# A change to a kernel

A Trainium2 kernel in raw Bass. Each change is traced through the code before it is run; then its result is given, and at the end why.

## The inputs

From the reference program:

~~~python
kernel_name = 'mk_gnn_resnorm_d2_gnn_r64_693cf9'
~~~

The reference program's inputs, by name, type and shape:

~~~text
x: float32 [100000, 64]
src: int32 [50000]
dst: int32 [50000]
edge_type_64: int32 [50000]
edge_weight1: float32 [50000, 1]
L0_gnn_W1l: float32 [64, 64]
L0_gnn_b1l: float32 [64]
L0_gnn_W1r: float32 [64, 64]
L0_gnn_g1: float32 [64]
L0_gnn_beta1: float32 [64]
L0_gnn_W2l: float32 [64, 64]
L0_gnn_b2l: float32 [64]
L0_gnn_W2r: float32 [64, 64]
L0_gnn_g2: float32 [64]
L0_gnn_beta2: float32 [64]
L1_gnn_basis: float32 [64, 64, 64]
L1_gnn_comp: float32 [64, 64]
L1_gnn_bias: float32 [64]
L1_gnn_res_w: float32 [64, 64]
L1_gnn_res_b: float32 [64]
L1_gnn_gamma: float32 [64]
L1_gnn_beta: float32 [64]
~~~

## The kernel

This version passes the check below. Parts that the changes do not touch are left out, as marked.

~~~python
import concourse.bass as bass
from concourse import mybir
from contextlib import ExitStack
N = 100000
E = 50000
D = 64
R = 64
B = 64
EPS = 1e-5
P = 128
TILES = -(-E // (8 * P)) * 8
LAST_TILE = E // P
LAST_ROWS = E - LAST_TILE * P
BLOCKS = 4
TB = TILES // BLOCKS
SUPERS = TILES // 8
HALF = P // 2
RTILES = -(-(E // HALF + R) // 16) * 8
HB = -(-2 * RTILES // P)
RSUPERS = RTILES // 8
RTB = RTILES // BLOCKS
J = 16
CH = P * J
# ... lines 24 to 29 stand in the diff
assert TROWS >= DUMP + 2 * P
fp32 = mybir.dt.float32
bf16 = mybir.dt.bfloat16
i32 = mybir.dt.int32
ALU = mybir.AluOpType
ACT = mybir.ActivationFunctionType
AX = mybir.AxisListType
ds = bass.ds
VECS = ["b1", "g1", "be1", "b2", "g2", "be2", "bias", "res_b", "gamma", "beta"]
class Scope:
    def __init__(self, nc, tag):
        self.nc, self.tag, self.stack, self.sems = nc, tag, ExitStack(), []
    def sb(self, name, shape, dt=fp32):
        return self.stack.enter_context(self.nc.sbuf_tensor(f"{self.tag}_{name}", shape, dt))
    def ps(self, name, shape, dt=fp32):
        return self.stack.enter_context(self.nc.psum_tensor(f"{self.tag}_{name}", shape, dt))
    def sem(self, name):
        self.sems.append(self.nc.alloc_semaphore(f"{self.tag}_{name}"))
        return self.sems[-1]
    def block(self):
        return self.stack.enter_context(self.nc.Block())
    def __enter__(self):
        return self
    def __exit__(self, *error):
        self.stack.close()
        if self.sems:
            self.nc.clear_and_free_semaphores(self.sems)
            self.nc.all_engine_barrier()
        return False
def tile_rows(tensor, first, count, partitions=P, each=J):
    return tensor[ds(first, count), :].rearrange("(p j) d -> p (j d)", j=each)
def bc(ap, shape, axis):
    return ap.unsqueeze(axis).to_broadcast(shape)
class Chain:
    def __init__(self, eng, sem):
        self.eng, self.sem, self.n = eng, sem, 0
    def __call__(self, ins):
        self.n += 1
        ins.then_inc(self.sem, 1)
        self.eng.wait_ge(self.sem, self.n)
class Persistent:
    def __init__(self, s):
        self.ident = s.sb("ident", [P, P])
        self.onesf = s.sb("onesf", [P, P])
        self.onesb = s.sb("onesb", [P, P], bf16)
        self.before = s.sb("before", [P, 2, 2 * P])
# ... lines 76 to 84 left out
        self.wst1 = s.sb("wst1", [P, D])
        self.wst2 = s.sb("wst2", [P, D])
        self.wblk = s.sb("wblk", [P, 4, P])
        self.gcols = s.sb("gcols", [P, 4])
# ... lines 89 to 95 stand in the diff
        self.dcol2 = s.sb("dcol2", [P, RTILES])
        self.ddump2 = s.sb("ddump2", [P, RTILES])
        self.wcol2 = s.sb("wcol2", [P, RTILES])
        self.wrow = s.sb("wrow", [1, RTILES], i32)
    def vec(self, name):
        return self.vecs[:, VECS.index(name), :]
# ... lines 102 to 106 left out
def setup_phase(nc, g, sort, io, dr, t1_filled):
    s = Scope(nc, "su")
    with s:
# ... lines 110 to 116 left out
        wrel = s.sb("wrel", [R, D * D])
# ... lines 118 to 131 left out
        htype = s.sb("htype", [P, HB])
# ... lines 133 to 150 left out
        stored = s.sem("stored")
# ... lines 152 to 157 left out
        def _(sp):
            sp.wait_ge(rows_padded, 4)
            full = 3 * TB * P
# ... lines 161 to 214 left out
        def _(pe):
# ... lines 216 to 238 left out
            for b in range(SUPERS):
                last = nc.tensor.matmul(ps_count[:, :, :], g.onesb[:, :], sort.onehot[:, 8 * b:8 * b + 8, :],
# ... lines 241 to 253 left out
        def _(dve):
            step = Chain(dve, dve_steps)
# ... lines 256 to 270 left out
            nc.vector.tensor_scalar(cent[:, :], g.ident[0:D, 0:D], -1.0 / D, None, ALU.add).then_inc(centering_made, 1)
            for h in range(2):
                half = slice(h * D, (h + 1) * D)
# ... lines 274 to 284 left out
            for q in range(4):
                t = slice(q * TB, (q + 1) * TB)
                nc.vector.tensor_tensor(sort.onehot[:, t, :], bc(g.iota_rel[:, :], [P, TB, R], 1),
                                        bc(tcol[:, t], [P, TB, R], 2), ALU.is_equal).then_inc(onehot_made, 1)
# ... lines 289 to 300 left out
            nc.vector.tensor_copy(g.biases[:, :, :], bc(g.vec("bias"), [P, J, D], 1))
# ... lines 302 to 304 left out
            step(nc.vector.tensor_scalar(halves_i[:, :], count_i[:, :], 6, None, ALU.arith_shift_right))
            step(nc.vector.tensor_scalar(halves_f[:, :], halves_i[:, :], 1.0, None, ALU.max))
            step(nc.vector.tensor_tensor_scan(hend[:, :], g.onesf[:, 0:R], halves_f[:, :], 0.0, ALU.mult, ALU.add))
            step(nc.vector.tensor_tensor(sort.base[:, :], hend[:, :], halves_f[:, :], ALU.subtract))
            step(nc.vector.tensor_scalar(sort.base[:, :], sort.base[:, :], float(HALF), None, ALU.mult))
            step(nc.vector.tensor_tensor(cmp[:, :, :], bc(g.iota_half[:, :], [P, HB, R], 2),
                                         bc(hend[:, :], [P, HB, R], 1), ALU.is_ge))
            step(nc.vector.tensor_reduce(htype[:, :], cmp[:, :, :], AX.X, ALU.add))
# ... lines 313 to 320 stand in the diff
        XD = 0 if relation else D
        xg = s.sb("xg", [P, 4, 2, D + 2 * XD])
        xb = s.sb("xb", [P, 2, 2, P]) if relation else None
        gidx = s.sb("gidx", [P, 4, 2], i32)
# ... lines 325 to 335 left out
        lf = s.sb("lf", [P, J * D])
# ... lines 337 to 348 left out
        ps_t = s.ps("ps_t", [P, 512])
# ... lines 350 to 367 left out
        turned = s.sem("turned")
# ... lines 369 to 371 left out
        lin_stored = s.sem("lin_stored")
        filled = s.sem("filled")
        ranked, rank_used, summed, masked = s.sem("ranked"), s.sem("rank_used"), s.sem("summed"), s.sem("masked")
        placed, last_steps = s.sem("placed"), s.sem("last_steps")
        xr_loaded, xc_summed, xc_meaned = s.sem("xr_loaded"), s.sem("xc_summed"), s.sem("xc_meaned")
        xc_scaled, xc_ready, xc_stored = s.sem("xc_scaled"), s.sem("xc_ready"), s.sem("xc_stored")
# ... lines 378 to 384 stand in the diff
                if b - a == 1:
                    body(a, a)
                else:
                    with eng.Fori(a, b) as c:
                        body(c, a)
        def parts(at):
            return 0 if not 0 <= at < CHUNKS else PLAST if at == CHUNKS - 1 else P
# ... lines 392 to 394 left out
        def _(sp):
# ... lines 396 to 400 left out
            def load_weights(grp, q, old):
# ... lines 402 to 406 left out
                for i in range(2):
                    sp.dma_start(wslot[:, q, i, :], wrel[ds(rows[i], 2 * D), :]).then_inc(w_loaded[q], 16)
# ... lines 409 to 412 left out
            def body(c, at):
                for q in range(4):
# ... lines 415 to 418 left out
                    if q == 1 and fill is not None and parts(at):
                        sp.dma_start(tile_rows(fill[0], c * CH, CH), fill[1]).then_inc(filled, 16)
            over_supers(sp, body)
            if fill is not None:
                sp.wait_ge(filled, 16 * CHUNKS)
        @block.gpsimd
        def _(pool):
            def gather(c, q, used):
# ... lines 427 to 432 left out
                pool.sem_inc(pool_tick, 1)
# ... lines 434 to 439 left out
            if table_filled is not None:
                pool.wait_ge(table_filled, 16 * CHUNKS)
# ... lines 442 to 461 left out
        def _(dve):
# ... lines 463 to 468 left out
            def select(c, q, used):
# ... lines 470 to 480 left out
                for i in range(2):
                    col = ds(2 * grp + i, 1)
                    last = nc.vector.scalar_tensor_tensor(dup[:, q, i, :], drow[:, q, :], dcol[:, col],
                                                          g.before[:, i, :], ALU.is_equal, ALU.mult)
                last.then_inc(select_ready, 1)
            def place(c, h):
# ... lines 487 to 490 left out
                nc.vector.tensor_tensor(work[:, :, :], ps_r[:, 0:4, :], bc(sort.base[:, :], [P, 4, R], 1),
                                        ALU.add).then_inc(summed, 1)
                dve.wait_ge(summed, b + 1)
                nc.vector.tensor_tensor(sort.base[:, :], sort.base[:, :], ps_r[:, 4, :],
                                        ALU.add).then_inc(rank_used, 1)
                nc.vector.tensor_tensor(work[:, :, :], work[:, :, :], sort.onehot[:, ds(4 * b, 4), :],
                                        ALU.mult).then_inc(masked, 1)
                dve.wait_ge(masked, b + 1)
                nc.vector.tensor_reduce(sort.pos[:, ds(4 * b, 4)], work[:, :, :], AX.X, ALU.add).then_inc(placed, 1)
            def add_other(c, at):
# ... lines 501 to 505 left out
                nc.vector.tensor_tensor(xs[0:n, :], xr[0:n, :], xf[0:n, :, :].rearrange("p a b -> p (a b)"),
                                        ALU.add).then_inc(xc_summed, 1)
            def means(c, at):
                n = parts(at)
                dve.wait_ge(xc_summed, c + 1)
                nc.vector.tensor_reduce(xmean[0:n, :], xs[0:n, :].rearrange("p (j d) -> p j d", d=D), AX.X,
                                        ALU.add).then_inc(xc_meaned, 1)
                dve.wait_ge(xc_meaned, c + 1)
                nc.vector.tensor_scalar(xmean[0:n, :], xmean[0:n, :], 1.0 / D, None, ALU.mult).then_inc(xc_scaled, 1)
            def subtract_means(c, at):
# ... lines 516 to 518 left out
                nc.vector.tensor_tensor(x3, x3, bc(xmean[0:n, :], [n, J, D], 2), ALU.subtract).then_inc(xc_ready, 1)
# ... lines 520 to 522 left out
            def body(c, at):
                for q in range(4):
# ... lines 525 to 535 left out
                    nc.vector.scalar_tensor_tensor(first[:, q, :], ps_d[:, :], 1.0,
                                                   ddump[:, cols], ALU.min, ALU.mult).then_inc(dups_read, 1)
# ... lines 538 to 540 left out
                    nc.vector.tensor_tensor(sidx[:, q, :], first[:, q, :], dcol[:, cols],
                                            ALU.add).then_inc(sidx_ready, 1)
                    if sort and q in (1, 3):
                        place(c, q // 2)
                    if x0 is not None and q == 0 and parts(at - 1):
                        subtract_means(c - 1, at - 1)
                    if x0 is not None and q == 2 and parts(at):
                        add_other(c, at)
                    if x0 is not None and q == 3 and parts(at):
                        means(c, at)
# ... lines 551 to 560 stand in the diff
            if x0 is not None:
                subtract_means(CHUNKS - 1, CHUNKS - 1)
            if sort:
                dve.wait_ge(placed, 2 * SUPERS)
                step = Chain(dve, last_steps)
                step(nc.vector.tensor_copy(pos_i[:, :], sort.pos[:, :]))
                step(nc.vector.tensor_scalar(tile_i[:, :], pos_i[:, :], 7, None, ALU.arith_shift_right))
# ... lines 568 to 571 left out
        def _(pe):
            def rank(c, h):
# ... lines 574 to 581 left out
                for k in range(4):
                    last = nc.tensor.matmul(ps_r[:, 4, :], g.onesb[:, :], sort.onehot[:, ds(4 * b + k, 1), :],
                                            start=(k == 0), stop=(k == 3))
                last.then_inc(ranked, 1)
            def body(c, at):
                for q in range(4):
# ... lines 588 to 594 left out
                    for j in range(2):
                        for i in range(2):
                            last = nc.tensor.matmul(ps_d[:, j:j + 1],
                                                    dup[:, q, i, j * P:(j + 1) * P], g.onesb[:, 0:1],
                                                    start=(i == 0), stop=(i == 1))
                    last.then_inc(dups_counted, 1)
# ... lines 601 to 614 left out
                    for i in range(2):
                        last = nc.tensor.matmul(ps_z[a][:, i if relation else 0, :],
# ... lines 617 to 619 left out
                    last.then_inc(z_ready, 1)
                    n = parts(at)
                    if n and q < 2:
# ... lines 623 to 626 left out
                        for k in range(4):
                            last = nc.tensor.transpose(ps_t[:, k * n:(k + 1) * n], xf[0:n, 4 * q + k, :],
                                                       g.ident[0:n, 0:n])
                        last.then_inc(turned, 1)
                    if n and q >= 2:
# ... lines 632 to 635 left out
                        for k in range(4):
                            last = nc.tensor.matmul(ps_l[0:n, k * P:(k + 1) * P], xt[:, h, k * n:(k + 1) * n],
                                                    wblk, start=True, stop=True)
                        last.then_inc(lin_ready, 1)
# ... lines 640 to 642 left out
                    for j in range(2):
                        for i in range(Z):
                            last = nc.tensor.matmul(ps_o[a][:, j * width:j * width + D],
# ... lines 646 to 648 left out
                    last.then_inc(out_ready, 1)
            over_supers(pe, body)
        @block.scalar
        def _(act):
            def spread_rows(c, q, old):
# ... lines 654 to 658 left out
                for h in range(2):
                    rows = slice(h * HALF, (h + 1) * HALF)
                    last = nc.scalar.copy(xb[rows, a, :, h * D:(h + 1) * D], xg[rows, q, :, :])
                last.then_inc(spread, 1)
# ... lines 663 to 665 left out
            def load_other(c, at):
                act.dma_start(xr[0:parts(at), :], chunk(x0, c, at)).then_inc(xr_loaded, 16)
            def store_sums(c, at):
                act.dma_start(chunk(xc_out, c, at), xs[0:parts(at), :]).then_inc(xc_stored, 16)
# ... lines 670 to 674 left out
            def body(c, at):
                for q in range(4):
# ... lines 677 to 684 left out
                    nc.scalar.copy(zs[:, a, :, :], ps_z[a][:, :, :]).then_inc(z_copied, 1)
                    n = parts(at)
                    if n and q < 2:
                        act.wait_ge(turned, 2 * c + q + 1)
                        if at > 0:
                            act.wait_ge(lin_ready, 2 * c + q - 1)
                        nc.scalar.copy(xt[:, q, 0:4 * n], ps_t[:, 0:4 * n]).then_inc(turned_copied, 1)
                    act.wait_ge(out_ready, grp + 1)
                    if at > 0:
# ... lines 694 to 700 stand in the diff
                        act.wait_ge(xc_ready, c)
                        store_sums(c - 1, at - 1)
                    if q == 2 and parts(at + 1):
                        if x0 is not None:
                            act.wait_ge(xc_summed, c + 1)
                        act.wait_ge(turned, 2 * c + 2)
                        load_rows(c + 1, at + 1)
                    if q == 3 and x0 is not None and parts(at + 1):
                        act.wait_ge(xc_summed, c + 1)
                        load_other(c + 1, at + 1)
            over_supers(act, body)
# ... lines 712 to 739 stand in the diff
    def __init__(self, nc, g, s, table, first_tile):
        self.nc, self.g, self.table, self.first_tile = nc, g, table, first_tile
        self.idx = s.sb("rec_idx", [P, DEEP, 4], i32)
        self.val = s.sb("rec_val", [P, DEEP, 4, 4])
# ... lines 744 to 749 left out
    def stage(self, eng):
        def run(c, j, n, age):
            if age >= DEEP:
                eng.wait_ge(self.landed[j], self.done(c, j))
            cols = ds(4 * c + self.first_tile, 4)
            self.nc.vector.tensor_copy(self.idx[:, j, :], self.g.posidx[:, cols])
            self.nc.vector.tensor_copy(self.val[:, j, :, :], self.g.rec[:, cols, :]).then_inc(self.staged, 1)
        return run
    def done(self, c, j):
        return 64 * ((c - j) // DEEP) if isinstance(c, int) else 16 * (c - j)
    def scatter(self, pool):
        def run(c, j, n, age):
            pool.wait_ge(self.staged, c + 1)
            pool.sem_inc(self.tick, 1)
# ... lines 764 to 775 left out
def norm_phase1(nc, g, table, lin, h_out, recs):
    s = Scope(nc, "n1")
    with s:
        W = J * (D + 1)
        tin = s.sb("tin", [P, DEEP, W])
        rin = s.sb("rin", [P, DEEP, J * D])
        a = s.sb("a", [P, DEEP, J * D])
        sq = s.sb("sq", [P, 2, J * D])
# ... lines 784 to 787 left out
        ps_t = [s.ps(f"ps_t{k}", [P, J // 2, P]) for k in range(2)]
# ... lines 789 to 791 left out
        stored = [s.sem(f"stored{j}") for j in range(DEEP)]
        d1, inverted, divided, summed = s.sem("deg_max"), s.sem("inverted"), s.sem("divided"), s.sem("summed")
        squared, reduced, rooted = s.sem("squared"), s.sem("reduced"), s.sem("rooted")
        rsigma, scaled = s.sem("rsigma"), s.sem("scaled")
        turned, clipped, back, h_ready = s.sem("turned"), s.sem("clipped"), s.sem("back"), s.sem("h_ready")
        block = s.block()
        @block.sync
        def _(sp):
            def load(c, j, n, age):
                if age >= DEEP:
                    sp.wait_ge(summed, c - DEEP + 1)
                sp.dma_start(tin[0:n, j, :], tile_rows(table, c * CH, n * J)).then_inc(loaded[j], 16)
                sp.dma_start(rin[0:n, j, :], tile_rows(lin, c * CH, n * J)).then_inc(loaded[j], 16)
            def store(c, j, n, age):
                sp.wait_ge(h_ready, c + 1)
                sp.dma_start(tile_rows(h_out, c * CH, n * J), out[0:n, j, :]).then_inc(stored[j], 16)
# ... lines 808 to 828 left out
            def variance(c, j, n, age):
                dve.wait_ge(squared, c + 1)
                nc.vector.tensor_reduce(var[0:n, j, :], wide(sq[:, j % 2, :], n), AX.X, ALU.add).then_inc(reduced, 1)
            def invert_root(c, j, n, age):
                dve.wait_ge(rooted, c + 1)
                nc.vector.reciprocal(var[0:n, j, :], var[0:n, j, :]).then_inc(rsigma, 1)
            def scale(c, j, n, age):
                dve.wait_ge(rsigma, c + 1)
                a3 = wide(a[:, j, :], n)
                nc.vector.tensor_tensor(a3, a3, bc(var[0:n, j, :], [n, J, D], 2), ALU.mult).then_inc(scaled, 1)
# ... lines 839 to 860 left out
            def square(c, j, n, age):
                act.wait_ge(summed, c + 1)
                if age >= 2:
                    act.wait_ge(reduced, c - 1)
                nc.scalar.activation(sq[0:n, j % 2, :], a[0:n, j, :], ACT.Square).then_inc(squared, 1)
# ... lines 866 to 869 left out
            def clip(c, j, n, age):
                act.wait_ge(turned, c + 1)
                if age >= 2:
                    act.wait_ge(back, c - 1)
                nc.scalar.activation(ht[:, j % 2, :, 0:n], ps_t[j % 2][:, :, 0:n], ACT.Relu, bias=g.gcols[:, 1:2],
                                     scale=g.gcols[:, 0:1]).then_inc(clipped, 1)
# ... lines 876 to 886 left out
def full(c, j, each):
    return each * ((c - j) // DEEP + 1) if isinstance(c, int) else each // DEEP * (c - j) + each
def norm_phase2(nc, g, table, lin, xc, x1_out, recs):
    s = Scope(nc, "n2")
    with s:
        W = J * D
        tin = s.sb("tin", [P, DEEP, W])
        rin = s.sb("rin", [P, DEEP, W])
        xin = s.sb("xin", [P, DEEP, W])
        a = s.sb("a", [P, DEEP, W])
        sq = s.sb("sq", [P, 2, W])
# ... lines 898 to 902 left out
        ps_t = [s.ps(f"ps_t{k}", [P, J // 2, P]) for k in range(2)]
# ... lines 904 to 906 left out
        x_loaded = [s.sem(f"x_loaded{j}") for j in range(DEEP)]
        stored = [s.sem(f"stored{j}") for j in range(DEEP)]
        divided, summed, squared, reduced = s.sem("divided"), s.sem("summed"), s.sem("squared"), s.sem("reduced")
        rooted, rsigma, scaled = s.sem("rooted"), s.sem("rsigma"), s.sem("scaled")
        turned, clipped, back, joined = s.sem("turned"), s.sem("clipped"), s.sem("back"), s.sem("joined")
# ... lines 912 to 916 left out
            def load(c, j, n, age):
                if age >= DEEP:
                    sp.wait_ge(summed, c - DEEP + 1)
                sp.dma_start(tin[0:n, j, :], tile_rows(table, c * CH, n * J)).then_inc(loaded[j], 16)
                sp.dma_start(rin[0:n, j, :], tile_rows(lin, c * CH, n * J)).then_inc(loaded[j], 16)
# ... lines 922 to 925 left out
            def store(c, j, n, age):
                sp.wait_ge(out_ready, c + 1)
                sp.dma_start(tile_rows(x1_out, c * CH, n * J), out[0:n, j, :]).then_inc(stored[j], 16)
# ... lines 929 to 946 left out
            def variance(c, j, n, age):
                dve.wait_ge(squared, c + 1)
                nc.vector.tensor_reduce(var[0:n, j, :], wide(sq[:, j % 2, :], n), AX.X, ALU.add).then_inc(reduced, 1)
            def invert_root(c, j, n, age):
                dve.wait_ge(rooted, c + 1)
                nc.vector.reciprocal(var[0:n, j, :], var[0:n, j, :]).then_inc(rsigma, 1)
            def scale(c, j, n, age):
                dve.wait_ge(rsigma, c + 1)
                a3 = wide(a[:, j, :], n)
                nc.vector.tensor_tensor(a3, a3, bc(var[0:n, j, :], [n, J, D], 2), ALU.mult).then_inc(scaled, 1)
            def join(c, j, n, age):
                dve.wait_ge(back, c + 1)
                dve.wait_ge(x_loaded[j], full(c, j, 16))
                if age >= DEEP:
                    dve.wait_ge(stored[j], full(c, j, 16) - 16)
                nc.vector.tensor_tensor(out[0:n, j, :].rearrange("p (k b) -> p k b", b=P), ps_h[j % 2][0:n, :, :],
                                        xin[0:n, j, :].rearrange("p (k b) -> p k b", b=P),
                                        ALU.add).then_inc(joined, 1)
# ... lines 965 to 978 left out
        def _(pe):
            def turn(c, j, n, age):
# ... lines 981 to 983 left out
                for k in range(J // 2):
                    last = nc.tensor.transpose(ps_t[j % 2][:, k, 0:n], a[0:n, j, k * P:(k + 1) * P],
                                               g.ident[0:n, 0:n])
                last.then_inc(turned, 1)
            def turn_back(c, j, n, age):
# ... lines 989 to 991 left out
                for k in range(J // 2):
                    last = nc.tensor.matmul(ps_h[j % 2][0:n, k, :], ht[:, j % 2, k, 0:n], g.wblk[:, 3, :],
# ... lines 994 to 997 left out
        def _(act):
            def square(c, j, n, age):
                act.wait_ge(summed, c + 1)
                if age >= 2:
                    act.wait_ge(reduced, c - 1)
                nc.scalar.activation(sq[0:n, j % 2, :], a[0:n, j, :], ACT.Square).then_inc(squared, 1)
            def root(c, j, n, age):
                act.wait_ge(reduced, c + 1)
                nc.scalar.activation(var[0:n, j, :], var[0:n, j, :], ACT.Sqrt, bias=g.eps[0:n, :],
                                     scale=1.0 / D).then_inc(rooted, 1)
            def clip(c, j, n, age):
                act.wait_ge(turned, c + 1)
                if age >= 2:
                    act.wait_ge(back, c - 1)
                nc.scalar.activation(ht[:, j % 2, :, 0:n], ps_t[j % 2][:, :, 0:n], ACT.Relu, bias=g.gcols[:, 3:4],
                                     scale=g.gcols[:, 2:3]).then_inc(clipped, 1)
            def square2(c, j, n, age):
                act.wait_ge(joined, c + 1)
                if age >= 2:
                    act.wait_ge(reduced2, c - 1)
                nc.scalar.activation(sq2[0:n, j % 2, :], out[0:n, j, :], ACT.Square).then_inc(squared2, 1)
            def root2(c, j, n, age):
                act.wait_ge(reduced2, c + 1)
                nc.scalar.activation(var2[0:n, j, :], var2[0:n, j, :], ACT.Sqrt, bias=g.eps[0:n, :],
                                     scale=1.0 / D).then_inc(rooted2, 1)
            over_chunks(act, [(root2, 5), (root, 2), (clip, 3), (square, 1), (square2, 4)])
def reload_phase(nc, g, recs, dst2, type_rows):
    s = Scope(nc, "re")
    with s:
        rec = s.sb("rec", [P, RTILES, 4])
        htype = s.sb("htype", [1, RTILES, 2], i32)
        rows = s.sb("rows", [RTB, BLOCKS, P])
        ps_rows = s.ps("ps_rows", [RTB, BLOCKS, P])
        types_loaded = s.sem("types_loaded")
        loaded, turned, copied, stored = s.sem("loaded"), s.sem("turned"), s.sem("copied"), s.sem("stored")
        steps = s.sem("steps")
        block = s.block()
        @block.sync
        def _(sp):
            sp.dma_start(rec[:, :, :].rearrange("p t f -> p (t f)"),
                         recs.rearrange("(p t) f -> p (t f)", p=P)).then_inc(loaded, 16)
            sp.dma_start(htype[:, :, :].rearrange("p t h -> p (t h)"),
                         type_rows[0:2 * RTILES].unsqueeze(0)).then_inc(types_loaded, 16)
            sp.wait_ge(copied, 1)
            sp.dma_start(dst2.rearrange("(b r p) -> r b p", b=BLOCKS, p=P), rows[:, :, :]).then_inc(stored, 16)
            sp.wait_ge(stored, 16)
        @block.vector
        def _(dve):
            dve.wait_ge(loaded, 16)
            nc.vector.tensor_copy(g.dcol2[:, :], rec[:, :, 1]).then_inc(steps, 1)
            nc.vector.tensor_copy(g.srcidx2[:, :], rec[:, :, 0])
            nc.vector.tensor_copy(g.wcol2[:, :], rec[:, :, 2])
            dve.wait_ge(types_loaded, 16)
            nc.vector.tensor_copy(g.wrow[:, :], htype[:, :, 0]).then_inc(steps, 1)
            dve.wait_ge(steps, 2)
            nc.vector.tensor_tensor(g.wrow[:, :], g.wrow[:, :], htype[:, :, 1], ALU.add)
            dve.wait_ge(steps, 1)
            nc.vector.tensor_tensor(g.ddump2[:, :].rearrange("p (g j) -> p g j", j=2),
                                    bc(g.dumpcol[:, :], [P, RTILES // 2, 2], 1),
                                    g.dcol2[:, :].rearrange("p (g j) -> p g j", j=2), ALU.subtract)
        @block.tensor
        def _(pe):
            pe.wait_ge(steps, 1)
            for b in range(BLOCKS):
                last = nc.tensor.transpose(ps_rows[:, b, :], g.dcol2[:, b * RTB:(b + 1) * RTB], g.ident[:, :])
            last.then_inc(turned, 1)
        @block.scalar
# ... lines 1065 to 1071 stand in the diff
        tin = s.sb("tin", [P, DEEP, W])
        rin = s.sb("rin", [P, DEEP, W])
        y = s.sb("y", [P, DEEP, W])
        sq = s.sb("sq", [P, DEEP, W])
        acc = s.sb("acc", [P, W])
        acc2 = s.sb("acc2", [P, W])
        both = s.sb("both", [P, 2, D])
# ... lines 1079 to 1144 stand in the diff
            nc.vector.tensor_reduce(both[:, 0, :], acc[:, :].rearrange("p (j d) -> p d j", d=D), AX.X, ALU.add)
            nc.vector.tensor_reduce(both[:, 1, :], acc2[:, :].rearrange("p (j d) -> p d j", d=D), AX.X,
                                    ALU.add).then_inc(folded, 1)
            dve.wait_ge(totalled, 1)
            step(nc.vector.tensor_scalar(mean[:, :], ps_sum[:, 0, :], 1.0 / N, None, ALU.mult))
            step(nc.vector.tensor_tensor(m2[:, :], mean[:, :], mean[:, :], ALU.mult))
            nc.vector.scalar_tensor_tensor(var[:, :], ps_sum[:, 1, :], 1.0 / N, m2[:, :], ALU.mult,
                                           ALU.subtract).then_inc(var_ready, 1)
            dve.wait_ge(rooted, 1)
# ... lines 1154 to 1165 stand in the diff
        xin = s.sb("xin", [P, DEEP, W])
        a = s.sb("a", [P, DEEP, W])
        at = s.sb("at", [P, 2, J // 2, P])
        sq = s.sb("sq", [P, 2, W])
        out = s.sb("out", [P, DEEP, W])
        var = s.sb("var", [P, DEEP, J])
        ps_t = [s.ps(f"ps_t{k}", [P, J // 2, P]) for k in range(2)]
        ps_c = [s.ps(f"ps_c{k}", [P, J // 2, P]) for k in range(2)]
        y_loaded = [s.sem(f"y_loaded{j}") for j in range(DEEP)]
# ... lines 1175 to 1226 stand in the diff
                pe.wait_ge(joined, c + 1)
                if age >= 2:
                    pe.wait_ge(copied, c - 1)
                for k in range(J // 2):
                    last = nc.tensor.transpose(ps_t[j % 2][:, k, 0:n], a[0:n, j, k * P:(k + 1) * P],
                                               g.ident[0:n, 0:n])
                last.then_inc(turned, 1)
            def centre(c, j, n, age):
                pe.wait_ge(copied, c + 1)
                if age >= 2:
                    pe.wait_ge(out_ready, c - 1)
                for k in range(J // 2):
# ... lines 1239 to 1252 stand in the diff
                    act.wait_ge(reduced, c - 1)
                nc.scalar.activation(sq[0:n, j % 2, :].rearrange("p (k b) -> p k b", b=P), ps_c[j % 2][0:n, :, :],
                                     ACT.Square).then_inc(squared, 1)
            def root(c, j, n, age):
# ... lines 1257 to 1263 stand in the diff
    dr = {"t1": table("sums1", [TROWS, D + 1]), "t2": table("sums2", [TROWS, D]), "t3": table("sums3", [TROWS, D]),
          "lin1": table("lin1", [N, D]), "lin2": table("lin2", [N, D]), "lin3": table("lin3", [N, D]),
          "h1": table("h1", [N, D]), "xc": table("xc", [N, D]), "x1": table("x1", [N, D]), "y": table("y", [N, D]),
          "recs": table("recs", [P * RTILES, 4]), "dst1": table("dst1", [TILES * P]),
          "dst2": table("dst2", [RTILES * P]), "wrel": table("wrel", [2 * R * D, D]),
          "htype": table("htype", [HB * P], i32)}
    top = Scope(nc, "g")
    with top:
# ... lines 1272 to 1274 left out
        with mid:
            sort = Sort(mid)
            setup_phase(nc, g, sort, io, dr, t1_filled)
            edge_phase(nc, g, "e1", io["x"], dr["dst1"], g.srcidx, g.dcol, g.ddump, dr["t1"], D + 1, g.wst1,
                       dr["lin1"], g.wblk[:, 0, :], g.vec("b1"), SUPERS, sort=sort, table_filled=t1_filled,
                       fill=(dr["t2"], g.zero[:, 0:J * D]))
        norm_phase1(nc, g, dr["t1"], dr["lin1"], dr["h1"], dr["recs"])
        edge_phase(nc, g, "e2", dr["h1"], dr["dst1"], g.srcidx, g.dcol, g.ddump, dr["t2"], D, g.wst2,
# ... lines 1283 to 1293 stand in the diff
def kernel(**inputs):
    import numpy as _np
    import concourse.bacc as _bacc
    from concourse import mybir as _mybir
# ... lines 1298 to 1308 left out
~~~

## The check

Each version is built for the chip and then run in the instruction-level simulator with its race detector on. The run must end, and the outputs must be finite and agree with the reference within bounds. A version can fail by a data race, a semaphore race, a deadlock, NaN or inf, wrong values, a read of memory that it has not written, or a refusal by the build. The simulator fills memory that was never written with NaN and refuses most reads of bytes that still belong to an earlier tile. The race detector takes semaphore waits and drains, with what follows from them, as order. Queue order serves between TensorE's matmuls and transposes, except in the row-tile case below; on another engine it does not order a compute instruction's write after an earlier compute instruction's read, whatever the distance. It also counts as data races, when nothing orders them, two engines on one PSUM bank and 32-partition quadrant, reads included; two matmuls from different row tiles of one tiling mode into one bank and quadrant; and two Pool instructions in which different Q7 cores both read or both write the same 16 partitions, the cores being counted from each operand's start partition. A wait on an engine's compute instruction covers its earlier compute instructions. Most reads of SBUF or PSUM bytes last written under another tensor's name are refused, padding included.

## Change 1, to the kernel above

~~~diff
--- before.py
+++ after.py
@@ -24,6 +24,8 @@
 CHUNKS = -(-N // CH)
 PLAST = (N - (CHUNKS - 1) * CH) // J
 assert PLAST * J == N - (CHUNKS - 1) * CH and CHUNKS == SUPERS and TILES % 8 == 0
+KEEP = 20
+assert KEEP % 4 == 0
 TRASH = N
 DUMP = N + 1
 TROWS = CHUNKS * CH
@@ -89,7 +91,8 @@
         self.vecs = s.sb("vecs", [P, len(VECS), D])
         self.eps = s.sb("eps", [P, 1])
         self.inv = s.sb("inv", [P, CHUNKS * J])
-        self.bnab = s.sb("bnab", [P, 2, D])
+        self.bnab = s.sb("bnab", [P, 1, D])
+        self.shiftcol = s.sb("shiftcol", [P, 1])
         self.zero = s.sb("zero", [P, J * (D + 1)])
         self.biases = s.sb("biases", [P, J, D])
         self.srcidx2 = s.sb("srcidx2", [P, RTILES], i32)
@@ -313,8 +316,10 @@
             nc.vector.tensor_scalar(htype_i[:, :], htype[:, :], float(R - 1), float(D), ALU.min,
                                     ALU.mult).then_inc(types_made, 1)
 def edge_phase(nc, g, tag, x, dst_rows, srcidx, dcol, ddump, table, width, wst, lin_out, wblk, lin_bias, supers,
-               wcol=None, wrel=None, sort=None, table_filled=None, fill=None, x0=None, xc_out=None):
+               wcol=None, wrel=None, sort=None, table_filled=None, fill=None, x0=None, xc_out=None,
+               keep=None):
     s = Scope(nc, tag)
+    kept_chunks = 0 if keep is None else KEEP
     relation = wrel is not None
     degree = width > D
     with s:
@@ -378,7 +383,7 @@
         block = s.block()
         last_super = supers - 1
         def over_supers(eng, body):
-            cuts = sorted({0, 1, CHUNKS - 2, CHUNKS - 1, CHUNKS, CHUNKS + 1, last_super, supers})
+            cuts = sorted({0, 1, *([kept_chunks, kept_chunks + 1] if keep is not None else []), CHUNKS - 2, CHUNKS - 1, CHUNKS, CHUNKS + 1, last_super, supers})
             for a, b in zip(cuts, cuts[1:]):
                 if b > supers:
                     break
@@ -551,10 +556,12 @@
                     if parts(at) and q >= 2:
                         h, n = q - 2, parts(at)
                         dve.wait_ge(lin_ready, 2 * c + h + 1)
-                        if at > 0:
-                            dve.wait_ge(lin_stored, 16 * c)
+                        if at > kept_chunks:
+                            dve.wait_ge(lin_stored, 16 * (c - kept_chunks))
+                        half = slice(h * 512, (h + 1) * 512)
                         nc.vector.tensor_tensor(
-                            lf[0:n, h * 512:(h + 1) * 512].rearrange("p (j d) -> p j d", d=D),
+                            (lf[0:n, half] if at >= kept_chunks else keep[:, ds(c, 1), half].rearrange(
+                                "p c x -> p (c x)")).rearrange("p (j d) -> p j d", d=D),
                             ps_l[0:n, :].rearrange("p (j d) -> p j d", d=D),
                             bc(lin_bias[0:n, :], [n, 8, D], 1), ALU.add).then_inc(lin_done, 1)
             over_supers(dve, body)
@@ -694,7 +701,7 @@
                         act.wait_ge(scattered, 32 * (grp - 3))
                     nc.scalar.copy(outs[:, q, :, :].rearrange("p j w -> p (j w)"),
                                    ps_o[a][:, 0:2 * width]).then_inc(out_copied, 1)
-                    if q == 0 and parts(at - 1):
+                    if q == 0 and parts(at - 1) and at > kept_chunks:
                         act.wait_ge(lin_done, 2 * c)
                         act.dma_start(chunk(lin_out, c - 1, at - 1), lf[0:parts(at - 1), :]).then_inc(lin_stored, 16)
                     if q == 1 and x0 is not None and parts(at - 1):
@@ -712,28 +719,39 @@
             if parts(last_super):
                 act.wait_ge(lin_done, 2 * CHUNKS)
                 act.dma_start(chunk(lin_out, CHUNKS - 1, CHUNKS - 1), lf[0:PLAST, :]).then_inc(lin_stored, 16)
-            act.wait_ge(lin_stored, 16 * CHUNKS)
+            act.wait_ge(lin_stored, 16 * (CHUNKS - kept_chunks))
             if x0 is not None:
                 act.wait_ge(xc_ready, CHUNKS)
                 store_sums(CHUNKS - 1, CHUNKS - 1)
                 act.wait_ge(xc_stored, 16 * CHUNKS)
 DEEP = 4
 PEEL = 3 * DEEP
-def over_chunks(eng, stages):
+def over_chunks(eng, stages, keep=0):
     deepest = max(lag for _, lag in stages)
-    def step(s, j, fixed):
+    def step(s, j, fixed, kept):
         for stage, lag in stages:
             if fixed and not 0 <= s - lag < CHUNKS:
                 continue
             n = PLAST if fixed and s - lag == CHUNKS - 1 else P
-            stage(s - lag, (j - lag) % DEEP, n, s - lag if fixed else PEEL)
-    for t in range(PEEL):
-        step(t, t % DEEP, True)
-    with eng.Fori(PEEL // DEEP, (CHUNKS - 1) // DEEP) as k:
-        for j in range(DEEP):
-            step(DEEP * k + j, j, False)
-    for t in range(CHUNKS - 1, CHUNKS + deepest):
-        step(t, t % DEEP, True)
+            age = s - lag if fixed else PEEL
+            if keep and fixed:
+                kept = s - lag < keep
+            stage(s - lag, (j - lag) % DEEP, n, age, *([kept] if keep else []))
+    def peeled(a, b):
+        for t in range(a, b):
+            step(t, t % DEEP, True, False)
+    def looped(a, b, kept):
+        with eng.Fori(a // DEEP, b // DEEP) as k:
+            for j in range(DEEP):
+                step(DEEP * k + j, j, False, kept)
+    peeled(0, PEEL)
+    if keep:
+        looped(PEEL, keep, True)
+        peeled(keep, keep + PEEL)
+        looped(keep + PEEL, CHUNKS - 1, False)
+    else:
+        looped(PEEL, CHUNKS - 1, False)
+    peeled(CHUNKS - 1, CHUNKS + deepest)
 def wide(ap, n, row=D):
     return ap[0:n, :].rearrange("p (j d) -> p j d", d=row)
 class RecordScatter:
@@ -1065,7 +1083,9 @@
         def _(act):
             act.wait_ge(turned, 1)
             nc.scalar.copy(rows[:, :, :], ps_rows[:, :, :]).then_inc(copied, 1)
-def stats_phase(nc, g, table, lin, y_out):
+def keep_chunk(keep, c):
+    return keep[:, ds(c, 1), :].rearrange("p c x -> p (c x)")
+def stats_phase(nc, g, table, lin, y_out, keep):
     s = Scope(nc, "st")
     with s:
         W = J * D
@@ -1079,66 +1099,79 @@
         mean = s.sb("mean", [P, D])
         var = s.sb("var", [P, D])
         m2 = s.sb("m2", [P, D])
+        shift2 = s.sb("shift2", [P, 2, D])
         ps_sum = s.ps("ps_sum", [P, 2, D])
+        ps_shift = s.ps("ps_shift", [P, P])
         t_loaded = [s.sem(f"t_loaded{j}") for j in range(DEEP)]
         r_loaded = [s.sem(f"r_loaded{j}") for j in range(DEEP)]
         stored = [s.sem(f"stored{j}") for j in range(DEEP)]
         cleared, clipped, y_ready, squared = s.sem("cleared"), s.sem("clipped"), s.sem("y_ready"), s.sem("squared")
         acc_added, acc2_added = s.sem("acc_added"), s.sem("acc2_added")
         folded, totalled, rooted, steps = s.sem("folded"), s.sem("totalled"), s.sem("rooted"), s.sem("steps")
-        var_ready = s.sem("var_ready")
+        act_tick = s.sem("act_tick")
+        var_ready, shift_ready, shift_turned = s.sem("var_ready"), s.sem("shift_ready"), s.sem("shift_turned")
         block = s.block()
         @block.sync
         def _(sp):
-            def load(c, j, n, age):
+            def load(c, j, n, age, kept):
                 if age >= DEEP:
                     sp.wait_ge(y_ready, c - DEEP + 1)
                 sp.dma_start(tin[0:n, j, :], tile_rows(table, c * CH, n * J)).then_inc(t_loaded[j], 16)
-                sp.dma_start(rin[0:n, j, :], tile_rows(lin, c * CH, n * J)).then_inc(r_loaded[j], 16)
-            def store(c, j, n, age):
+                if not kept:
+                    sp.dma_start(rin[0:n, j, :], tile_rows(lin, c * CH, n * J)).then_inc(r_loaded[j], 16)
+            def store(c, j, n, age, kept):
+                if kept:
+                    return
                 sp.wait_ge(y_ready, c + 1)
                 sp.dma_start(tile_rows(y_out, c * CH, n * J), y[0:n, j, :]).then_inc(stored[j], 16)
-            over_chunks(sp, [(load, 0), (store, 2)])
+            over_chunks(sp, [(load, 0), (store, 2)], KEEP)
             for j in range(DEEP):
-                sp.wait_ge(stored[j], 16 * len(range(j, CHUNKS, DEEP)))
+                sp.wait_ge(stored[j], 16 * len(range(KEEP + j, CHUNKS, DEEP)))
         @block.scalar
         def _(act):
-            def clip(c, j, n, age):
-                act.wait_ge(r_loaded[j], full(c, j, 16))
-                nc.scalar.activation(rin[0:n, j, :], rin[0:n, j, :], ACT.Relu).then_inc(clipped, 1)
-            def square(c, j, n, age):
+            def clip(c, j, n, age, kept):
+                if not kept:
+                    act.wait_ge(r_loaded[j], full(c - KEEP, j, 16))
+                lin_rows = keep_chunk(keep, c) if kept else rin[0:n, j, :]
+                nc.scalar.activation(lin_rows, lin_rows, ACT.Relu).then_inc(clipped, 1)
+            def square(c, j, n, age, kept):
                 act.wait_ge(y_ready, c + 1)
                 if age >= DEEP:
-                    act.wait_ge(acc2_added, c - DEEP + 1)
-                nc.scalar.activation(sq[0:n, j, :], y[0:n, j, :], ACT.Square).then_inc(squared, 1)
-            over_chunks(act, [(clip, 0), (square, 1)])
+                    act.wait_ge(acc2_added, c - DEEP + 2)
+                y_rows = keep_chunk(keep, c) if kept else y[0:n, j, :]
+                if kept:
+                    act.sem_inc(act_tick, 1)
+                nc.scalar.activation(sq[0:n, j, :], y_rows, ACT.Square).then_inc(squared, 1)
+            over_chunks(act, [(clip, 0), (square, 1)], KEEP)
             act.wait_ge(var_ready, 1)
             nc.scalar.activation(var[:, :], var[:, :], ACT.Sqrt, bias=g.eps[:, :], scale=1.0).then_inc(rooted, 1)
         @block.gpsimd
         def _(pool):
-            nc.gpsimd.memset(acc[:, :], 0.0).then_inc(acc_added, 1)
-            def add(c, j, n, age):
-                pool.wait_ge(y_ready, c + 1)
-                pool.wait_ge(acc_added, c + 1)
-                nc.gpsimd.tensor_tensor(acc[0:n, :], acc[0:n, :], y[0:n, j, :], ALU.add).then_inc(acc_added, 1)
-            over_chunks(pool, [(add, 1)])
+            nc.gpsimd.memset(acc2[:, :], 0.0).then_inc(acc2_added, 1)
+            def add_squares(c, j, n, age):
+                pool.wait_ge(squared, c + 1)
+                pool.wait_ge(acc2_added, c + 1)
+                nc.gpsimd.tensor_tensor(acc2[0:n, :], acc2[0:n, :], sq[0:n, j, :], ALU.add).then_inc(acc2_added, 1)
+            over_chunks(pool, [(add_squares, 1)])
         @block.vector
         def _(dve):
-            nc.vector.memset(acc2[:, :], 0.0).then_inc(acc2_added, 1)
-            def make_y(c, j, n, age):
+            nc.vector.memset(acc[:, :], 0.0).then_inc(acc_added, 1)
+            def make_y(c, j, n, age, kept):
                 dve.wait_ge(t_loaded[j], full(c, j, 16))
                 dve.wait_ge(clipped, c + 1)
-                if age >= DEEP:
-                    dve.wait_ge(stored[j], full(c, j, 16) - 16)
+                if not kept and not (isinstance(c, int) and c < KEEP + DEEP):
+                    dve.wait_ge(stored[j], full(c - KEEP, j, 16) - 16)
                     dve.wait_ge(acc_added, c - DEEP + 2)
                     dve.wait_ge(squared, c - DEEP + 1)
-                nc.vector.scalar_tensor_tensor(y[0:n, j, :], tin[0:n, j, :], 0.0, rin[0:n, j, :], ALU.max,
+                lin_rows, y_rows = [keep_chunk(keep, c)] * 2 if kept else [rin[0:n, j, :], y[0:n, j, :]]
+                nc.vector.scalar_tensor_tensor(y_rows, tin[0:n, j, :], 0.0, lin_rows, ALU.max,
                                                ALU.add).then_inc(y_ready, 1)
-            def add_squares(c, j, n, age):
-                dve.wait_ge(squared, c + 1)
-                dve.wait_ge(acc2_added, c + 1)
-                nc.vector.tensor_tensor(acc2[0:n, :], acc2[0:n, :], sq[0:n, j, :], ALU.add).then_inc(acc2_added, 1)
-            over_chunks(dve, [(make_y, 0), (add_squares, 2)])
+            def add(c, j, n, age, kept):
+                dve.wait_ge(y_ready, c + 1)
+                dve.wait_ge(acc_added, c + 1)
+                y_rows = keep_chunk(keep, c) if kept else y[0:n, j, :]
+                nc.vector.tensor_tensor(acc[0:n, :], acc[0:n, :], y_rows, ALU.add).then_inc(acc_added, 1)
+            over_chunks(dve, [(make_y, 0), (add, 1)], KEEP)
             step = Chain(dve, steps)
             dve.wait_ge(acc_added, CHUNKS + 1)
             dve.wait_ge(acc2_added, CHUNKS + 1)
@@ -1154,12 +1187,19 @@
             step(nc.vector.reciprocal(m2[:, :], var[:, :]))
             step(nc.vector.tensor_tensor(g.bnab[:, 0, :], g.vec("gamma"), m2[:, :], ALU.mult))
             step(nc.vector.tensor_tensor(mean[:, :], mean[:, :], g.bnab[:, 0, :], ALU.mult))
-            nc.vector.tensor_tensor(g.bnab[:, 1, :], g.vec("beta"), mean[:, :], ALU.subtract)
+            for h in range(2):
+                last = nc.vector.tensor_tensor(shift2[:, h, :], g.vec("beta"), mean[:, :], ALU.subtract)
+            last.then_inc(shift_ready, 1)
+            dve.wait_ge(shift_turned, 1)
+            nc.vector.tensor_copy(g.shiftcol[:, :], ps_shift[:, 0:1])
         @block.tensor
         def _(pe):
             pe.wait_ge(folded, 1)
             nc.tensor.matmul(ps_sum[:, :, :], g.onesf[:, :], both[:, :, :], start=True, stop=True).then_inc(totalled, 1)
-def final_phase(nc, g, x1, y, out_dram):
+            pe.wait_ge(shift_ready, 1)
+            nc.tensor.transpose(ps_shift[:, :], shift2[:, :, :].rearrange("p h d -> p (h d)"),
+                                g.ident[:, :]).then_inc(shift_turned, 1)
+def final_phase(nc, g, x1, y, out_dram, keep):
     s = Scope(nc, "fi")
     with s:
         W = J * D
@@ -1175,52 +1215,54 @@
         x_loaded = [s.sem(f"x_loaded{j}") for j in range(DEEP)]
         stored = [s.sem(f"stored{j}") for j in range(DEEP)]
         gained, joined, turned, copied = s.sem("gained"), s.sem("joined"), s.sem("turned"), s.sem("copied")
-        shifted = s.sem("shifted")
         centred, squared, reduced = s.sem("centred"), s.sem("squared"), s.sem("reduced")
         rooted, rsigma, out_ready = s.sem("rooted"), s.sem("rsigma"), s.sem("out_ready")
         block = s.block()
         @block.sync
         def _(sp):
-            def load(c, j, n, age):
+            def load(c, j, n, age, kept):
                 if age >= DEEP:
                     sp.wait_ge(turned, c - DEEP + 1)
-                sp.dma_start(a[0:n, j, :], tile_rows(y, c * CH, n * J)).then_inc(y_loaded[j], 16)
+                if not kept:
+                    sp.dma_start(a[0:n, j, :], tile_rows(y, c * CH, n * J)).then_inc(y_loaded[j], 16)
                 sp.dma_start(xin[0:n, j, :], tile_rows(x1, c * CH, n * J)).then_inc(x_loaded[j], 16)
-            def store(c, j, n, age):
+            def store(c, j, n, age, kept):
                 sp.wait_ge(out_ready, c + 1)
                 sp.dma_start(tile_rows(out_dram, c * CH, n * J), out[0:n, j, :]).then_inc(stored[j], 16)
-            over_chunks(sp, [(load, 0), (store, 5)])
+            over_chunks(sp, [(load, 0), (store, 6)], KEEP)
             for j in range(DEEP):
                 sp.wait_ge(stored[j], 16 * len(range(j, CHUNKS, DEEP)))
         @block.gpsimd
         def _(pool):
-            def gain(c, j, n, age):
-                pool.wait_ge(y_loaded[j], full(c, j, 16))
-                a3 = wide(a[:, j, :], n)
-                nc.gpsimd.tensor_tensor(a3, a3, bc(g.bnab[0:n, 0, :], [n, J, D], 1), ALU.mult).then_inc(gained, 1)
+            def join(c, j, n, age):
+                pool.wait_ge(x_loaded[j], full(c, j, 16))
                 pool.wait_ge(gained, c + 1)
-                nc.gpsimd.tensor_tensor(a3, a3, bc(g.bnab[0:n, 1, :], [n, J, D], 1), ALU.add).then_inc(shifted, 1)
-            over_chunks(pool, [(gain, 0)])
+                nc.gpsimd.tensor_tensor(a[0:n, j, :], a[0:n, j, :], xin[0:n, j, :], ALU.add).then_inc(joined, 1)
+            over_chunks(pool, [(join, 1)])
         @block.vector
         def _(dve):
-            def join(c, j, n, age):
-                dve.wait_ge(x_loaded[j], full(c, j, 16))
-                dve.wait_ge(shifted, c + 1)
-                nc.vector.tensor_tensor(a[0:n, j, :], a[0:n, j, :], xin[0:n, j, :], ALU.add).then_inc(joined, 1)
-            def variance(c, j, n, age):
+            def gain(c, j, n, age, kept):
+                if kept and age >= DEEP:
+                    dve.wait_ge(turned, c - DEEP + 1)
+                if not kept:
+                    dve.wait_ge(y_loaded[j], full(c - KEEP, j, 16))
+                y_rows = keep_chunk(keep, c).rearrange("p (j d) -> p j d", d=D) if kept else wide(a[:, j, :], n)
+                nc.vector.tensor_tensor(wide(a[:, j, :], n), y_rows, bc(g.bnab[0:n, 0, :], [n, J, D], 1),
+                                        ALU.mult).then_inc(gained, 1)
+            def variance(c, j, n, age, kept):
                 dve.wait_ge(squared, c + 1)
                 nc.vector.tensor_reduce(var[0:n, j, :], wide(sq[:, j % 2, :], n), AX.X, ALU.add).then_inc(reduced, 1)
-            def invert_root(c, j, n, age):
+            def invert_root(c, j, n, age, kept):
                 dve.wait_ge(rooted, c + 1)
                 nc.vector.reciprocal(var[0:n, j, :], var[0:n, j, :]).then_inc(rsigma, 1)
-            def scale(c, j, n, age):
+            def scale(c, j, n, age, kept):
                 dve.wait_ge(rsigma, c + 1)
                 if age >= DEEP:
                     dve.wait_ge(stored[j], full(c, j, 16) - 16)
                 nc.vector.tensor_tensor(wide(out[:, j, :], n),
                                         ps_c[j % 2][0:n, :, :].rearrange("p k (i d) -> p (k i) d", d=D),
                                         bc(var[0:n, j, :], [n, J, D], 2), ALU.mult).then_inc(out_ready, 1)
-            over_chunks(dve, [(variance, 3), (join, 1), (invert_root, 3), (scale, 3)])
+            over_chunks(dve, [(variance, 4), (gain, 0), (invert_root, 4), (scale, 4)], KEEP)
         @block.tensor
         def _(pe):
             def turn(c, j, n, age):
@@ -1239,14 +1281,15 @@
                     last = nc.tensor.matmul(ps_c[j % 2][0:n, k, :], at[:, j % 2, k, 0:n], g.wblk[:, 3, :],
                                             start=True, stop=True)
                 last.then_inc(centred, 1)
-            over_chunks(pe, [(centre, 2), (turn, 1)])
+            over_chunks(pe, [(centre, 3), (turn, 2)])
         @block.scalar
         def _(act):
-            def copy_turned(c, j, n, age):
+            def shift_turned(c, j, n, age):
                 act.wait_ge(turned, c + 1)
                 if age >= 2:
                     act.wait_ge(centred, c - 1)
-                nc.scalar.copy(at[:, j % 2, :, 0:n], ps_t[j % 2][:, :, 0:n]).then_inc(copied, 1)
+                nc.scalar.activation(at[:, j % 2, :, 0:n], ps_t[j % 2][:, :, 0:n], ACT.Identity,
+                                     bias=g.shiftcol[:, :]).then_inc(copied, 1)
             def square(c, j, n, age):
                 act.wait_ge(centred, c + 1)
                 if age >= 2:
@@ -1257,7 +1300,7 @@
                 act.wait_ge(reduced, c + 1)
                 nc.scalar.activation(var[0:n, j, :], var[0:n, j, :], ACT.Sqrt, bias=g.eps[0:n, :],
                                      scale=1.0 / D).then_inc(rooted, 1)
-            over_chunks(act, [(root, 3), (square, 2), (copy_turned, 1)])
+            over_chunks(act, [(root, 4), (square, 3), (shift_turned, 2)])
 def gnn_kernel(nc, io, out):
     def table(name, shape, dt=fp32):
         return nc.dram_tensor(name, shape, dt).ap()
@@ -1283,11 +1326,15 @@
                    dr["lin2"], g.wblk[:, 1, :], g.vec("b2"), SUPERS,
                    fill=(dr["t3"], g.biases[:, :, :].rearrange("p j d -> p (j d)")), x0=io["x"], xc_out=dr["xc"])
         norm_phase2(nc, g, dr["t2"], dr["lin2"], dr["xc"], dr["x1"], dr["recs"])
-        reload_phase(nc, g, dr["recs"], dr["dst2"], dr["htype"])
-        edge_phase(nc, g, "e3", dr["x1"], dr["dst2"], g.srcidx2, g.dcol2, g.ddump2, dr["t3"], D, None,
-                   dr["lin3"], g.wblk[:, 2, :], g.vec("res_b"), RSUPERS, wcol=g.wcol2, wrel=dr["wrel"])
-        stats_phase(nc, g, dr["t3"], dr["lin3"], dr["y"])
-        final_phase(nc, g, dr["x1"], dr["y"], out)
+        late = Scope(nc, "late")
+        with late:
+            keep = late.sb("keep", [P, KEEP, J * D])
+            reload_phase(nc, g, dr["recs"], dr["dst2"], dr["htype"])
+            edge_phase(nc, g, "e3", dr["x1"], dr["dst2"], g.srcidx2, g.dcol2, g.ddump2, dr["t3"], D, None,
+                       dr["lin3"], g.wblk[:, 2, :], g.vec("res_b"), RSUPERS, wcol=g.wcol2, wrel=dr["wrel"],
+                       keep=keep)
+            stats_phase(nc, g, dr["t3"], dr["lin3"], dr["y"], keep)
+            final_phase(nc, g, dr["x1"], dr["y"], out, keep)
 _INS = ["x", "src", "dst", "edge_type_64", "edge_weight1", "L0_gnn_W1l", "L0_gnn_b1l", "L0_gnn_W1r", "L0_gnn_g1",
         "L0_gnn_beta1", "L0_gnn_W2l", "L0_gnn_b2l", "L0_gnn_W2r", "L0_gnn_g2", "L0_gnn_beta2", "L1_gnn_basis",
         "L1_gnn_comp", "L1_gnn_bias", "L1_gnn_res_w", "L1_gnn_res_b", "L1_gnn_gamma", "L1_gnn_beta"]
~~~

### Trace

1. Hunks in order.
- Constants: `KEEP = 20`.
- Persistent: `bnab` shrinks to [P,1,D]; `shiftcol` [P,1] is new.
- `edge_phase`: `keep` argument, `kept_chunks`, two new cuts. The `lin_done` target becomes `lf` or `keep`, and `lin_stored` is counted from 20. The ACT store is skipped while `at <= 20`, and the final wait shrinks.
- `over_chunks`: optional split at `keep`, with a fifth argument `kept`.
- `stats_phase`: chunks 0..19 live in `keep`. Pool now sums the squares (`acc2`) and DVE sums y (`acc`). The `act_tick` semaphore is added, and the shift is transposed through `ps_shift` into `shiftcol`.
- `final_phase`: gain moves to DVE, join to Pool, and the shift becomes an ACT bias after the transpose. Lags grow by one.
- Driver: scope `late` with `keep` [P,20,1024] around the last four phases.

2. Constants. CHUNKS = ceil(100000/2048) = 49, PLAST = 1696/16 = 106, SUPERS = 49. RTILES = ceil((781+64)/16)*8 = 424, RSUPERS = 53.

3. Cuts in e3: 0,1,20,21,47,48,49,50,52,53. The bodies have `at` = 0, 1 (c 1..19), 20, 21 (c 21..46), 47, 48, 49, 50 and 52. Does any loop mix kept and unkept chunks? The range with `at`=1 ends at 19 and 20 is alone, so no. For e1 and e2 the cuts are unchanged and `kept_chunks` is 0, so `at > kept_chunks` equals the old test.

4. `lf` reuse in e3. At c=20 DVE writes `lf` with no wait, as its first use. At `at`=21, ACT stores chunk 20 after `lin_done >= 42`, and DVE waits `lin_stored >= 16*(21-20)` = 16. That is exactly that store. At c=48 DVE waits 448, which is 28 stores (20..47). Chunk 48 is stored at `at`=49. The last wait, 16*29 = 464, matches 20..48. Each store is gated by the previous wait, so one semaphore carries one outstanding DMA.

5. The removed ACT wait on `lin_done` in kept chunks guarded only the `lf` store among the printed lines. PE's guard on `ps_l` stands in the omitted lines 632 to 635, which the diff does not touch.

6. Is `keep` fully written? Halves h=0,1 at q=2,3 write 512 columns each for c=0..19 with n=128: all 1024 columns and 128 partitions, under the name `keep`. Scope exit runs an all-engine barrier before stats reads it.

7. `over_chunks` with keep=20: peeled 0..11, loop k=3..4 (steps 12..19), peeled 20..31, loop k=8..11 (32..47), peeled 48..48+deepest. In the kept loop s-lag is at most 19. In the later loop, with lag 6, it is at least 26. The peeled part between recomputes `kept` per stage. Slots agree because 20, 32 and 48 are multiples of 4. Engines called without `keep` loop differently, but their counts come from c.

8. Stats loads. `rin` is first loaded at c=20. Clip waits `full(0,0,16)` = 16 there. c=24 waits 32, its load having waited `y_ready >= 21`, which is make_y of 20. In the loop `16//4*(c-20-j)+16` gives 64 at c=32, the fourth load of slot 0 (20,24,28,32). The count is right.

9. Stats `y` slots. c=20..23 write fresh slots, and the waits are skipped. At c=24: `stored[0] >= full(4,0,16)-16` = 16, the store of chunk 20. `acc_added >= 22` means memset plus adds 0..20. `squared >= 21` means the square of 20. All three readers are covered. The final `stored` waits: j=0 has 20..48, eight stores; the other slots have seven. These match.

10. Kept make_y has no reuse wait. Does it need one? It waits `clipped >= c+1` and rewrites only chunk c of `keep` in place. Its readers, square and add, come after `y_ready >= c+1`. No chunk of `keep` is written twice by make_y, so none is needed.

11. `sq` and the sums. Pool's memset gives `acc2_added`=1, and the add of k gives k+2. Square at c waits c-2, the add of c-4, which is the last reader of that slot. The formula moved from +1 to +2 and is now exact. DVE's `acc` chain: memset 1, add(c) waits c+1. Each semaphore has one incrementing engine. `act_tick` is never waited on, so no wait depends on its 20 increments.

12. Stats progress. DVE make_y(s) needs store(s-4), issued at SP step s-2 after load(s-2), which needs `y_ready >= s-5`. It also needs square(s-4) from ACT step s-3. Both depend only on older make_y. ACT clip(s) precedes square(s-1) and needs load(s), which needs `y_ready >= s-3`. No cycle forms.

13. Shift. `mean` and `bnab` pass through `step`. Two subtractions fill both halves of `shift2` on 128 partitions, and the second increments `shift_ready`, which covers the first. PE transposes [128,128] fp32 into [128,128], so column 0 holds shift(d) at partition h*64+d. DVE reads it after `shift_turned`. Even if `ps_sum` and `ps_shift` share a bank, DVE's last `ps_sum` read precedes `shift_ready`, so no bank conflict arises.

14. Algebra. `ps_t[:, k, row]` has partition i*64+d, so a per-partition bias adds shift(d) before the centring matmul. y*gain + x1 + shift is the same sum reordered. Identity with a [P,1] fp32 SBUF bias is the ordinary scale-and-bias form in the Trainium skill's ScalarE page, reading PSUM and writing SBUF.

15. Final reuse of `a`. Kept gain at c waits `turned >= c-3`, the transpose of c-4, which itself follows Pool's join. Unkept loads wait the same before the DMA, and gain waits `y_loaded` counted from 20 (16 at c=20). `xin` is overwritten only after `turned`, hence after join. Pool's join reads and writes SBUF only, always from partition 0, so each core keeps its own partitions.

16. Final reuse elsewhere. `at` is rewritten after `centred >= c-1`, and `ps_c` after `out_ready >= c-1`, which follows square(c-2) and scale(c-2). Does variance(c) overwrite `var[j]` while scale(c-4) may still read it? Queue order would not serve. But squared(c) follows centre(c), which waited `out_ready >= c-1`, so scale(c-4) is complete. `ps_t` and `ps_c` are 4 KiB each, four in all: 8 banks, as before.

17. Final progress. DVE step s: variance(s-4) needs ACT square(s-4) at step s-1, then PE centre(s-4) at s-1, which needs scale(s-6) from DVE step s-2. gain(s) needs turn(s-4) at PE step s-2, from join(s-4) and gain(s-4). invert_root(s-4) needs root(s-4), first at ACT step s, behind shift_turned(s-3), turn(s-3) and gain(s-3). scale(s-4) needs store(s-8), SP step s-2, which needs scale(s-8) of DVE step s-4. All edges go back in time.

18. Space. `keep` is 81920 bytes. The stats phase's own tensors are 4*16384 + 2*4096 plus about 1.8 KB, 75.5 KB. Printed persistents are about 28.6 KB, but lines 76 to 84 are omitted, so the total cannot be formed. Against about 208 KiB, roughly 27 KB remains for them, and three or four [P,392] columns plus records need about 13 KB.

19. Weighing. No printed line leaves a race, a wrong count or a cycle. The riskiest new access is the unkept `y` slot reuse just after the switch at 20, closed by `dve.wait_ge(stored[j], full(c - KEEP, j, 16) - 16)` and its two companions. What remains is SBUF space and unseen guards. The forecast is a pass.

Verdict before the run: it passes the check (chance of passing: 85 in 100).

### Result

The version passed the check.

## Why change 1 passed

A near version failed with a data race:

~~~text
RaceCondition: Single-core race (core 0)
WRITE(st_sq) without proper synchronization with prior op READ(st_sq) which is Pool instruction #2871, but this WRITE is only synchronized with Pool instructions through #2870.
Prior Instruction I-11513 :  PL TensorTensor wait:S[st_acc2_added]>=1 out=[dt.float32@st_acc2_set:[[1024, 128], [1, 1024]]] in=[dt.float32@st_acc2_set:[[1024, 128], [1, 1024]], dt.float32@st_sq_set:[[4096, 128], [1, 1024]]] op=AluOpType.add  update:S[st_acc2_added]++1
[cut]
~~~

From that version to this one:

~~~diff
--- before.py
+++ after.py
@@ -1138,5 +1138,5 @@
                 act.wait_ge(y_ready, c + 1)
                 if age >= DEEP:
-                    act.wait_ge(acc2_added, c - DEEP + 1)
+                    act.wait_ge(acc2_added, c - DEEP + 2)
                 y_rows = keep_chunk(keep, c) if kept else y[0:n, j, :]
                 if kept:
~~~

The easy place to break was the reuse of the four `sq` slots in `stats_phase`. This change moves `add_squares` from DVE to Pool. Pool's memset brings `acc2_added` to 1 and the add of chunk k brings it to k+2, so a square at c needs c-2 before it overwrites the slot of chunk c-4. `act.wait_ge(acc2_added, c - DEEP + 2)` asks exactly that.

The near version had `+ 1`. At c=4 it waits for 1, which the memset alone meets. The message fits: the unordered reader is a Pool `TensorTensor` reading `st_sq` with wait `st_acc2_added>=1`, which by the code is the add of chunk 0. Order reached Pool #2870, likely the memset, and the read is #2871. The writer is likely the square of chunk 4; the message does not print it.

The same `+ 1` stood in the earlier passing kernel. There `add_squares` ran on DVE, and `act.wait_ge(y_ready, c + 1)` waited on make_y(c), issued after add_squares(c-4) on that engine. A wait on an engine's compute instruction covers its earlier compute instructions, by the check's stated rule. Moving the reader to Pool took that cover away. The counts come from the code; the need for order comes from the checker's rule and the message.

On a chip. No chip run of this version is shown, and a pass in the simulator leaves that open.

The trace in hindsight. The forecast was right. Step 11 decided it: memset 1, add of k at k+2, square at c waiting c-2 for the add of c-4, recounted and correct. It called the moved formula "now exact" but did not say why the old one passed, namely the cover through `y_ready` while the adds ran on DVE. Step 19 named the `y` slots as riskiest; their counts at c=24 (16, 22, 21) are correct too, but the near version broke at `sq`. Steps 5 and 18 rested partly on left-out lines: the `ps_l` guard and the space total. The pass settles, for the build and the checker, that the space fits and that no race is seen there.

To carry over. When a buffer's reader moves to another engine, recount the writer's reuse wait with the initial memset's increment included. Check also whether a wait on a different semaphore of the old engine had been covering a count that was one short.
